# A change to a kernel

A Trainium2 kernel in Tile for eight cores. Each change is traced through the code before it is run; then its result is given, and at the end why.

## The reference

~~~python
import numpy as np
import jax
import jax.numpy as jnp
def _softmax(x, axis=-1):
    return jax.nn.softmax(x, axis=axis)
def _gelu(x):
    return jax.nn.gelu(x, approximate=True)
def _silu(x):
    return jax.nn.silu(x)
def _sigmoid(x):
    return jax.nn.sigmoid(x)
def _layernorm(x, axis=-1, eps=1e-05):
    m = jnp.mean(x, axis=axis, keepdims=True)
    v = jnp.var(x, axis=axis, keepdims=True)
    return (x - m) / jnp.sqrt(v + eps)
def _scatter_add(tgt, idx, src, axis=0):
    return tgt.at[idx].add(src)
def _segment_sum(src, seg, n):
    return jax.ops.segment_sum(src, seg, n)
kernel_name = 'mk_seq_preln_d1_jaxref_r2_1cf509'
def setup_float32(seed: int=0):
    np.random.seed(seed)
    _w = jnp.asarray
    def _L0_attn_setup():
        import jax, jax.numpy as jnp
        import numpy as np
        key = jax.random.key(0)
        ks = jax.random.split(key, 5)
        B, S, D = (2, 1024, 512)
        scale = 0.02
        return {'x': jax.random.normal(ks[0], (B, S, D), dtype=jnp.float32), 'q_proj_weight': jax.random.normal(ks[1], (D, D), dtype=jnp.float32) * scale, 'k_proj_weight': jax.random.normal(ks[2], (D, D), dtype=jnp.float32) * scale, 'v_proj_weight': jax.random.normal(ks[3], (D, D), dtype=jnp.float32) * scale, 'o_proj_weight': jax.random.normal(ks[4], (D, D), dtype=jnp.float32) * scale}
    _L0_attn_in = _L0_attn_setup()
    def _L0_ffn_setup():
        import jax, jax.numpy as jnp
        import numpy as np
        FP8_MAX = 448.0
        def quant_fp8(x):
            amax = jnp.max(jnp.abs(x)).astype(jnp.float32)
            scale = jnp.minimum(FP8_MAX / jnp.maximum(amax, 1e-12), FP8_MAX)
            x_fp8 = jnp.clip(x * scale, -FP8_MAX, FP8_MAX).astype(jnp.float8_e4m3fn)
            return (x_fp8, 1.0 / scale)
        key = jax.random.key(0)
        k1, k2, k3 = jax.random.split(key, 3)
        B, S, IN, OUT = (4, 4096, 512, 512)
        input = jax.random.normal(k1, (B, S, IN), dtype=jnp.float32)
        bound = 1.0 / np.sqrt(IN)
        weight = jax.random.uniform(k2, (OUT, IN), dtype=jnp.float32, minval=-bound, maxval=bound)
        bias = jax.random.uniform(k3, (OUT,), dtype=jnp.float32, minval=-bound, maxval=bound)
        return {'input': input, 'weight': weight, 'bias': bias}
    _L0_ffn_in = _L0_ffn_setup()
    _d = {'L0_attn_x': _L0_attn_in['x'], 'L0_attn_q_proj_weight': _L0_attn_in['q_proj_weight'], 'L0_attn_k_proj_weight': _L0_attn_in['k_proj_weight'], 'L0_attn_v_proj_weight': _L0_attn_in['v_proj_weight'], 'L0_attn_o_proj_weight': _L0_attn_in['o_proj_weight'], 'L0_ffn_weight': _L0_ffn_in['weight'], 'L0_ffn_bias': _L0_ffn_in['bias']}
    _x0 = _d['L0_attn_x']
    _d['L0_attn_x'] = jax.random.normal(jax.random.fold_in(jax.random.key(0), 1), (8, 1024, 512), dtype=_x0.dtype)
    del _x0
    return _d
def reference_float32(L0_attn_x, L0_attn_q_proj_weight, L0_attn_k_proj_weight, L0_attn_v_proj_weight, L0_attn_o_proj_weight, L0_ffn_weight, L0_ffn_bias):
    def _L0_attn_ref(x, q_proj_weight, k_proj_weight, v_proj_weight, o_proj_weight):
        import jax, jax.numpy as jnp
        import numpy as np
        num_heads = 16
        B, S, d_in = x.shape
        d_k = q_proj_weight.shape[0]
        head_size = d_k // num_heads
        def split_heads(t):
            return t.reshape(B, S, num_heads, head_size).transpose(0, 2, 1, 3)
        q = split_heads(jnp.einsum('bsd,kd->bsk', x, q_proj_weight))
        k = split_heads(jnp.einsum('bsd,kd->bsk', x, k_proj_weight))
        v = split_heads(jnp.einsum('bsd,kd->bsk', x, v_proj_weight))
        scale = jnp.float32(head_size) ** (-0.5)
        scores = jnp.einsum('bhtc,bhkc->bhtk', q, k) * scale
        causal = jnp.tril(jnp.ones((S, S), dtype=bool))
        scores = jnp.where(causal, scores, -jnp.inf)
        attn = jax.nn.softmax(scores, axis=-1)
        out = jnp.einsum('bhtk,bhkc->bhtc', attn, v)
        out = out.transpose(0, 2, 1, 3).reshape(B, S, d_k)
        return jnp.einsum('bsv,dv->bsd', out, o_proj_weight)
    def _L0_ffn_ref(input, weight, bias):
        import jax, jax.numpy as jnp
        import numpy as np
        FP8_MAX = 448.0
        def quant_fp8(x):
            amax = jnp.max(jnp.abs(x)).astype(jnp.float32)
            scale = jnp.minimum(FP8_MAX / jnp.maximum(amax, 1e-12), FP8_MAX)
            x_fp8 = jnp.clip(x * scale, -FP8_MAX, FP8_MAX).astype(jnp.float8_e4m3fn)
            return (x_fp8, 1.0 / scale)
        prev_shape = input.shape
        x2d = input.reshape(-1, weight.shape[1])
        w_fp8, w_scale = quant_fp8(weight)
        x_fp8, x_scale = quant_fp8(x2d)
        acc = jnp.matmul(x_fp8.astype(jnp.float32), w_fp8.astype(jnp.float32).T)
        out2d = (acc * (x_scale * w_scale) + bias).astype(jnp.bfloat16)
        out = out2d.reshape(*prev_shape[:-1], weight.shape[0]).astype(input.dtype)
        return out
    x = L0_attn_x
    x = x + _L0_attn_ref(_layernorm(x, axis=-1), L0_attn_q_proj_weight, L0_attn_k_proj_weight, L0_attn_v_proj_weight, L0_attn_o_proj_weight)
    x = x + _L0_ffn_ref(_layernorm(x, axis=-1), L0_ffn_weight, L0_ffn_bias)
    return x
_drawn_inputs = setup_float32
def setup_float32(seed=0):
    import zlib
    import numpy as np
    out = dict(_drawn_inputs(seed))
    spreads = {}
    factors = {'L0_attn_q_proj_weight': 8.0,
     'L0_attn_k_proj_weight': 8.0,
     'L0_attn_v_proj_weight': 2.849,
     'L0_attn_o_proj_weight': 2.816,
     'L0_ffn_bias': 4.124}
    for name, (base, spread) in spreads.items():
        noise = np.random.default_rng([zlib.crc32(name.encode()), seed]).standard_normal(out[name].shape)
        drawn = base * np.exp(spread * noise) if base else spread * noise
        out[name] = jnp.asarray(drawn.astype(out[name].dtype))
    for name, factor in factors.items():
        out[name] = (out[name] * factor).astype(out[name].dtype)
    return out
def setup_inputs():
    return {k: jnp.asarray(v).astype(jnp.bfloat16) for k, v in setup_float32(0).items()}
def reference(**inputs):
    out = reference_float32(**{k: v.astype(jnp.float32) for k, v in inputs.items()})
    return jax.tree.map(lambda v: v.astype(jnp.bfloat16), out)
~~~

## The kernel

This version passes the check below. Parts that the changes do not touch are left out, as marked.

~~~python
import functools
from contextlib import ExitStack
import ml_dtypes
import numpy as np
import concourse.bass as bass
from concourse import mybir
from concourse.libnrt import (
    PhysicalAddress,
    get_dma_mask_from_physical,
    logical_to_physical_core_id,
)
F32 = mybir.dt.float32
# ... lines 13 to 17 left out
AX = mybir.AxisListType
# ... lines 19 to 22 left out
SCALE = float(HD) ** -0.5
OFFSET = 65.0 / SCALE
# ... lines 25 to 38 left out
def kernel(tc, ins, outs):
    nc = tc.nc
    with tc.tile_pool(name="flag", bufs=1) as fpool:
# ... lines 42 to 46 left out
def _layer(tc, ins, outs, redo, exact):
# ... lines 48 to 59 left out
    with (
        tc.tile_pool(name="const" + tag, bufs=1) as const,
        tc.tile_pool(name="big" + tag, bufs=1) as big,
        tc.tile_pool(name="work" + tag, bufs=3) as work,
        tc.tile_pool(name="ptile" + tag, bufs=12) as ptile,
        tc.tile_pool(name="ps" + tag, bufs=5, space=bass.MemoryType.PSUM) as ps,
        tc.tile_pool(name="pbg" + tag, bufs=2, space=bass.MemoryType.PSUM) as pbg,
        tc.tile_pool(name="pav" + tag, bufs=1, space=bass.MemoryType.PSUM) as pav,
        ExitStack() as early_stack,
    ):
        early = early_stack.enter_context(tc.tile_pool(name="early" + tag, bufs=1))
        def inline(arr, name):
            d = nc.inline_tensor(arr.astype(ml_dtypes.bfloat16), name=f"{name}_c{tag}")
            t = const.tile([128, 128], BF16, name=name)
# ... lines 74 to 77 left out
        triT, triT_d = inline(np.where(low.T, 0.0, -1e30), "triT")
        identf_d = nc.inline_tensor(np.eye(128, dtype=np.float32), name=f"identf_c{tag}")
        identf = const.tile([128, 128], F32, name="identf")
        biasb = const.tile([128, 512], BF16, name="biasb")
        xs = early.tile([128, 8, 512], BF16, name="xs")
        x_r = x_d[0].rearrange("(t p) d -> p t d", p=128)
        wn = {nm: early.tile([128, 4, 512], BF16, name=f"wn_{nm}") for nm in "qkvof"}
        def load_w(nm):
            nc.sync.dma_start(out=wn[nm][:], in_=w_d[nm].rearrange("(c p) d -> p c d", p=128))
        for t in range(4):
            nc.sync.dma_start(out=xs[:, t], in_=x_r[:, t])
        nc.sync.dma_start(out=ident[:], in_=ident_d[:])
        load_w("q")
        load_w("k")
        nc.sync.dma_start(out=tri[:], in_=tri_d[:])
        nc.sync.dma_start(out=triT[:], in_=triT_d[:])
        load_w("v")
        nc.sync.dma_start(out=xs[:, 4:8], in_=x_r[:, 4:8])
        load_w("o")
        load_w("f")
        nc.sync.dma_start(out=identf[:], in_=identf_d[:])
        nc.sync.dma_start(out=biasb[:], in_=b_d[:].partition_broadcast(128))
        junk = const.tile([128, 512], BF16, name="junk")
        nc.gpsimd.memset(junk[:], 0.0)
        heads = const.tile([128, 4, 128], BF16, name="heads")
        nc.gpsimd.memset(heads[:], 0.0)
        for j in range(4):
            nc.gpsimd.memset(heads[32 * j : 32 * j + 32, j], 1.0)
        ones = const.tile([128, 128], BF16, name="ones")
        nc.vector.memset(ones[:], 1.0)
        onesf = const.tile([1, 128], F32, name="onesf")
        nc.vector.memset(onesf[:], 1.0)
        eps = const.tile([128, 1], F32, name="eps")
        nc.vector.memset(eps[:], 1e-5)
        nc.scalar.preload_act_table_set("natural_log_exp_and_others")
        xnT = early.tile([128, 4, 1024], BF16, name="xnT")
        wT = {nm: (big if nm == "f" else early).tile([128, 4, 512], BF16, name=f"wT_{nm}") for nm in "qkvof"}
        qT = early.tile([128, 4, 1024], BF16, name="qT")
        kT = early.tile([128, 4, 1024], BF16, name="kT")
        va = early.tile([128, 8, HEADS, 34], BF16, name="va")
        nc.vector.memset(va[:, :, :, 32:33], 1.0)
        x2 = big.tile([128, 8, 512], F32, name="x2")
        hT = big.tile([128, 4, 1024], BF16, name="hT")
        amax = const.tile([128, 13], F32, name="amax")
        nc.vector.memset(amax[:, 8:13], 1e-12)
        nmq = [const.tile([128, 4, 4, 32], BF16, name=f"nmq{i}") for i in range(2)]
        for i in range(2):
            nc.vector.memset(nmq[i][:], 0.0)
        flip = [0]
        def copy(out_ap, in_ap, eng=None):
            if eng is None:
                flip[0] ^= 1
                eng = "v" if flip[0] else "s"
            if eng == "v":
                nc.vector.tensor_copy(out=out_ap, in_=in_ap)
            else:
                nc.scalar.copy(out=out_ap, in_=in_ap)
        starting = [True]
        def bg_f32(name):
            if starting[0]:
                return ps.tile([128, 512], F32, name="s", tag="s")
            return pbg.tile([128, 512], F32, name=name, tag="bg")
        def bg_b16(name):
            if starting[0]:
                return ps.tile([128, 8, 128], BF16, name="s16", tag="s")
            return pbg.tile([128, 8, 128], BF16, name=name, tag="bg")
        def stats(src):
            st = work.tile([128, 6], F32, name="st", bufs=6)
# ... lines 146 to 156 stand in the diff
                dc, kc = 2 * half + j // 4, j % 4
# ... lines 158 to 168 stand in the diff
            )
        def xn_t(t, eng):
            p = bg_b16("px")
            for dc in range(4):
                nc.tensor.transpose(p[:, dc], xns[t][:, dc * 128 : (dc + 1) * 128], ident[:])
            copy(xnT[:, :, t * 128 : (t + 1) * 128], p[:, 0:4], eng)
        def proj_qk(nm, g, c, eng):
            p = bg_f32("pqk")
            for dc in range(4):
                nc.tensor.matmul(
                    p[:],
                    wT[nm][:, dc, g * 128 : (g + 1) * 128],
                    xnT[:, dc, c * 512 : (c + 1) * 512],
                    start=dc == 0,
                    stop=dc == 3,
                )
            copy((qT if nm == "q" else kT)[:, g, c * 512 : (c + 1) * 512], p[:], eng)
        def proj_v(t, eng):
            p = bg_f32("pv")
            for dc in range(4):
                nc.tensor.matmul(
                    p[:], xnT[:, dc, t * 128 : (t + 1) * 128], wT["v"][:, dc], start=dc == 0, stop=dc == 3
                )
            copy(va[:, t, :, 0:32], p[:].rearrange("p (h e) -> p h e", h=HEADS), eng)
        negs = {}
        NS = 64
        kd = [early.tile([128, 4, 128], BF16, name=f"kd{g}") for g in range(4)]
        def proj_k_first(g):
            p = bg_f32("pqk")
            for dc in range(4):
                nc.tensor.matmul(
                    p[:], wT["k"][:, dc, g * 128 : (g + 1) * 128], xnT[:, dc, 0:512], start=dc == 0, stop=dc == 3
                )
            nc.vector.tensor_tensor(
# ... lines 203 to 235 stand in the diff
            p3 = p[:].rearrange("p (h k) -> p h k", h=4)
            nc.tensor.matmul(p3, qT[:, g, 0:128], kd[g][:], start=True, stop=False)
            nc.tensor.matmul(
                p3, ident[:], tri[:].unsqueeze(1).to_broadcast([128, 4, 128]), start=False, stop=True
            )
# ... lines 241 to 249 stand in the diff
                for j in range(4):
                    r = 32 * j
                    for ch in range(nch):
                        w = 512 if ch < half else (qb + 1) * 128
                        p = bg_f32("pe")
                        nc.tensor.matmul(
                            p[:, 0:w],
                            qT[r : r + 32, g, q0 : q0 + 128],
                            kT[r : r + 32, g, ch * 512 : ch * 512 + w],
                            start=True,
                            stop=ch < half,
                            skip_group_check=True,
                        )
                        if ch == half:
                            nc.tensor.matmul(
                                p[:, w - 128 : w], ident[:], tri[:], start=False, stop=True, skip_group_check=True
                            )
                        nc.vector.tensor_reduce(out=mx[:, j, ch : ch + 1], in_=p[:, 0:w], axis=AX.X, op=ALU.max)
                m1 = work.tile([128, 4], F32, name="mxe1")
                nc.vector.tensor_reduce(out=m1[:], in_=mx[:, :, 0:nch], axis=AX.X, op=ALU.max)
                nc.vector.tensor_scalar(out=nm[:, qb, :, 0], in0=m1[:], scalar1=-1.0, scalar2=None, op0=ALU.mult)
        standin_max = exact_max if exact else sampled_max
        standin_first = (lambda g: None) if exact else first_max
        def standin_t(g, c, eng):
            nm = nmq[g % 2]
            pt = bg_b16("ptn")
            for qb in range(4):
                nc.tensor.transpose(pt[:, qb], nm[:, qb].rearrange("p h e -> p (h e)"), ident[:])
            negT = work.tile([128, 512], BF16, name="negT")
            copy(negT[:], pt[:, 0:4].rearrange("p a b -> p (a b)"), eng)
            negs[(g, c)] = negT
        last_mm = [None]
        avs = {}
        attn_cs = {}
        rinv = const.tile([128, 4, 4, 8], F32, name="rinv")
        def scores(g, c, kp):
            negT = negs[(g, c // 2)]
            n0 = (c % 2) * 256
            diag = kp == c
            w = 384 if diag else 512
            sp = [ps.tile([128, 512], F32, name="s", tag="s") for j in range(4)]
            for i in range(2):
                lo = 128 if diag and i else 0
                for j in range(4):
                    r = 32 * j
                    nc.tensor.matmul(
                        sp[j][:, 256 * i : 256 * (i + 1) - lo],
                        kT[r : r + 32, g, (2 * kp + i) * 128 : (2 * kp + i + 1) * 128],
                        qT[r : r + 32, g, c * 256 + lo : (c + 1) * 256],
                        start=i == 0,
                        stop=False,
                        skip_group_check=True,
                    )
            if diag:
                for i in range(2):
                    for j in range(4):
                        r = 32 * j
                        nc.tensor.matmul(
                            sp[j][:, 256 * i : 256 + 128 * i],
                            ones[r : r + 32, :],
                            negT[r : r + 32, n0 + 128 * i : n0 + 256],
                            start=False,
                            stop=False,
                            skip_group_check=True,
                        )
                for j in range(4):
                    last = nc.tensor.matmul(
                        sp[j][:].rearrange("p (a b) -> p a b", a=2)[:, :, 0:128],
# ... lines 318 to 321 left out
                        skip_group_check=True,
                    )
            else:
                for j in range(4):
                    r = 32 * j
                    last = nc.tensor.matmul(
                        sp[j][:].rearrange("p (a b) -> p a b", a=2),
                        ones[r : r + 32, :],
                        negT[r : r + 32, n0 : n0 + 256].unsqueeze(1).to_broadcast([32, 2, 256]),
                        start=False,
                        stop=True,
                        skip_group_check=True,
                    )
            last_mm[0] = last.ins
            pts = []
            for j in range(4):
                pt = ptile.tile([128, 512], BF16, name="pt")
                nc.scalar.activation(pt[:, 0:w], sp[j][:, 0:w], ACTF.Exp, scale=SCALE)
                pts.append(pt)
            return pts
        def av(g, c, kp, pts):
            diag = kp == c
            if kp == 0:
                avs[(g, c)] = pav.tile([128, 2, 4, 33], F32, name="av")
            acc = avs[(g, c)]
            for j in range(4):
                for i in range(2):
                    for qb in range(2):
                        if diag and i and not qb:
                            continue
                        o = 256 if diag and i else 256 * i + 128 * qb
                        nc.tensor.matmul(
                            acc[:, qb, j],
                            pts[j][:, o : o + 128],
                            va[:, 2 * kp + i, 4 * g + j, 0:33],
                            start=kp == 0 and j == 0 and i == 0 and qb == 0,
                            stop=diag and j == 3 and i == 1,
                            skip_group_check=True,
                        )
            if not diag:
                return
            rl = rinv[:, c, g].rearrange("p (b h) -> p b h", b=2)
            nc.vector.reciprocal(out=rl, in_=acc[:, :, :, 32])
            b0 = 2 * (c % 2)
            nc.vector.tensor_tensor(
                out=attn_cs[c // 2][:, b0 : b0 + 2, g * 128 : (g + 1) * 128].rearrange("p b (h e) -> p b h e", h=4),
                in0=acc[:, :, :, 0:32],
                in1=rl.unsqueeze(3).to_broadcast([128, 2, 4, 32]),
                op=ALU.mult,
            )
        aTs = {}
        pos = {}
        def post_t(c, qb, eng, dcs=range(4)):
            t = 4 * c + qb
            if t not in aTs:
                aTs[t] = work.tile([128, 4, 128], BF16, name="aT")
            p = bg_b16("pat")
            for i, dc in enumerate(dcs):
                nc.tensor.transpose(p[:, i], attn_cs[c][:, qb, dc * 128 : (dc + 1) * 128], ident[:])
            copy(aTs[t][:, dcs[0] : dcs[-1] + 1], p[:, 0 : len(dcs)], eng)
        def post_o(c, qb, dcs=range(4)):
            t = 4 * c + qb
            if t not in pos:
                pos[t] = ps.tile([128, 512], F32, name="s", tag="s") if t >= 6 else bg_f32("po")
            if t >= 6 and 0 in dcs:
                nc.tensor.matmul(pos[t][:], ident[:], xs[:, t], start=True, stop=False)
            for dc in dcs:
                nc.tensor.matmul(pos[t][:], aTs[t][:, dc], wT["o"][:, dc], start=dc == 0 and t < 6, stop=dc == 3)
        def post_x(c, qb):
            t = 4 * c + qb
# ... lines 392 to 403 stand in the diff
                nc.vector.scalar_tensor_tensor(
                    out=nb[:], in0=mv[:, 0:1], scalar=-1.0, in1=rs[:], op0=ALU.mult, op1=ALU.mult
                )
                nc.scalar.activation(h32[:], pos[t][:], ACTF.Identity, bias=nb[:], scale=rs[:])
            else:
                nc.vector.tensor_scalar(
                    out=h32[:], in0=x2[:, t], scalar1=mv[:, 0:1], scalar2=rs[:], op0=ALU.subtract, op1=ALU.mult
                )
            h16 = work.tile([128, 512], BF16, name="h16")
            h16s[t] = h16
            nc.gpsimd.tensor_copy(out=h16[:], in_=h32[:])
            nc.vector.tensor_reduce(
                out=amax[:, t : t + 1], in_=h32[:], axis=AX.X, op=ALU.max, apply_absolute_value=True
            )
            if not last:
                nc.gpsimd.tensor_tensor(out=x2[:, t], in0=x2[:, t], in1=biasb[:], op=ALU.add)
        def post_c(c, qb, eng):
            t = 4 * c + qb
            ph = bg_b16("ph")
            for dc in range(4):
                nc.tensor.transpose(ph[:, dc], h16s[t][:, dc * 128 : (dc + 1) * 128], ident[:])
            copy(hT[:, :, t * 128 : (t + 1) * 128], ph[:, 0:4], eng)
        def part_max(dst, col):
            p = bg_f32("pm")
            nc.tensor.transpose(p[0:1, 0:128], col, identf[:])
            nc.vector.tensor_reduce(out=dst, in_=p[0:1, 0:128], axis=AX.X, op=ALU.max)
        def quant_scale(sc, am):
            a = work.tile([1, 1], F32, name="qa")
            nc.vector.tensor_scalar(out=a[:], in0=am, scalar1=1e-12, scalar2=None, op0=ALU.max)
            nc.vector.reciprocal(out=a[:], in_=a[:])
            nc.vector.tensor_scalar(out=sc[:, 0:1], in0=a[:], scalar1=448.0, scalar2=448.0, op0=ALU.mult, op1=ALU.min)
            nc.vector.reciprocal(out=sc[:, 1:2], in_=sc[:, 0:1])
        def bcast(sc, name):
            p = bg_f32("pb")
            nc.tensor.matmul(p[:, 0:2], onesf[:], sc, start=True, stop=True)
            dst = const.tile([128, 2], F32, name=name)
            nc.vector.tensor_copy(out=dst[:], in_=p[:, 0:2])
            return dst
        def grid_step(dst, y, m, step):
            if step == 0:
                nc.vector.tensor_scalar(
                    out=m.bitcast(U16), in0=y.bitcast(U16), scalar1=0x7F80, scalar2=None, op0=ALU.bitwise_and
                )
            elif step == 1:
                nc.vector.tensor_scalar(out=m, in0=m, scalar1=2.0**-6, scalar2=24.0, op0=ALU.max, op1=ALU.mult)
            elif step == 2:
                nc.vector.tensor_tensor(out=y, in0=y, in1=m, op=ALU.add)
            else:
                nc.vector.tensor_tensor(out=dst, in0=y, in1=m, op=ALU.subtract)
        def round_grid(dst, y, m):
            for step in range(4):
                grid_step(dst, y, m, step)
        def warm(n):
            p = bg_f32("pw")
# ... lines 458 to 472 stand in the diff
        warm(1)
        xn_t(2, "s")
# ... lines 475 to 488 stand in the diff
        standin_t(0, 0, "v")
        starting[0] = False
        wsc1 = const.tile([1, 2], F32, name="wsc1")
        wq = early.tile([128, 4, 512], BF16, name="wq")
        wsc = []
        am4 = const.tile([128, 4], F32, name="am4")
        def ffn_w_part(kc):
# ... lines 496 to 504 stand in the diff
        def ffn_w_scale():
            wsc.append(bcast(wsc1[:], "wsc"))
        wy = early.tile([128, 4, 512], BF16, name="wy")
        wm = early.tile([128, 4, 512], BF16, name="wm")
        def ffn_w_op(half, step):
            h = slice(2 * half, 2 * half + 2)
            y, m = wy[:, h], wm[:, h]
            if step == 0:
                nc.vector.tensor_scalar(
                    out=y, in0=wn["f"][:, h], scalar1=wsc[0][:, 0:1], scalar2=448.0, op0=ALU.mult, op1=ALU.min
                )
            elif step == 1:
                nc.vector.tensor_scalar(out=y, in0=y, scalar1=-448.0, scalar2=None, op0=ALU.max)
            else:
                grid_step(wq[:, h], y, m, step - 2)
        P = functools.partial
# ... lines 521 to 571 stand in the diff
        prev = None
        for i, (g, c, kp) in enumerate(batches):
            if c // 2 not in attn_cs:
                attn_cs[c // 2] = work.tile([128, 4, 512], BF16, name="attn_c", bufs=2)
            cur = scores(g, c, kp)
            if prev is not None:
                av(*batches[i - 1], prev)
            with tc.issue_after(last_mm[0]):
# ... lines 580 to 601 stand in the diff
            for k, (lo, hi) in enumerate(((0, 120), (120, 128))):
                nc.vector.tensor_reduce(out=ext[:, i, k : k + 1], in_=rall[:, lo:hi], axis=AX.X, op=op)
        for i, (op, lim) in enumerate(((ALU.is_gt, LIMIT), (ALU.is_lt, 1.0 / LIMIT))):
            nc.vector.tensor_scalar(
                out=amax[:, 9 + 2 * i : 11 + 2 * i],
                in0=ext[:, i],
                scalar1=lim,
                scalar2=1e30,
# ... lines 610 to 615 stand in the diff
        part_max(mine[:], am1[:])
        every = const.tile([1, 8, 1], F32, name="every")
        for qb in (2, 3):
# ... lines 619 to 624 stand in the diff
            )
            cc.wait_inc(cc.sems[0], inc, acquire=[every[:]])
        pg = bg_f32("pg")
        nc.tensor.matmul(pg[:, 0:8], onesf[:], every[:].rearrange("p r f -> p (r f)"), start=True, stop=True)
        warm(6)
        xsc = const.tile([128, 2], F32, name="xsc")
        gam = const.tile([128, 1], F32, name="gam")
        nc.vector.tensor_reduce(out=gam[:], in_=pg[:, 0:8], axis=AX.X, op=ALU.max)
        nc.vector.reciprocal(out=gam[:], in_=gam[:])
        nc.vector.tensor_scalar(
            out=xsc[:, 0:1], in0=gam[:], scalar1=448.0, scalar2=448.0, op0=ALU.mult, op1=ALU.min
        )
        order.enter_context(tc.manual_schedule(engines={mybir.EngineType.DVE}))
        yo = big.tile([128, 8, 512], BF16, name="yo")
        pfs = {}
        def ffn_q(t):
            qx = work.tile([128, 4, 128], BF16, name="qx")
            src = hT[:, :, t * 128 : (t + 1) * 128]
            y = work.tile([128, 4, 128], BF16, name="fy")
            m = work.tile([128, 4, 128], BF16, name="fm")
            if t == 0:
                nc.vector.tensor_scalar(
                    out=y[:], in0=src, scalar1=xsc[:, 0:1], scalar2=448.0, op0=ALU.mult, op1=ALU.min
                )
                nc.vector.tensor_scalar(out=y[:], in0=y[:], scalar1=-448.0, scalar2=None, op0=ALU.max)
            else:
                ys = work.tile([128, 4, 128], BF16, name="fys")
                nc.scalar.activation(ys[:], src, ACTF.Copy, scale=xsc[:, 0:1])
                nc.vector.tensor_scalar(
                    out=y[:], in0=ys[:], scalar1=448.0, scalar2=-448.0, op0=ALU.min, op1=ALU.max
                )
            round_grid(qx[:], y[:], m[:])
            pfs[t] = bg_f32("pf")
            for dc in range(4):
                nc.tensor.matmul(pfs[t][:], qx[:, dc], wT["f"][:, dc], start=dc == 0, stop=dc == 3)
        def ffn_y(t):
            nc.vector.scalar_tensor_tensor(
                out=yo[:, t], in0=pfs[t][:], scalar=xsc[:, 1:2], in1=x2[:, t], op0=ALU.mult, op1=ALU.add
            )
        ffn_q(0)
        nc.vector.reciprocal(out=xsc[:, 1:2], in_=xsc[:, 0:1])
        nc.vector.tensor_tensor(out=xsc[:, 1:2], in0=xsc[:, 1:2], in1=wsc[0][:, 1:2], op=ALU.mult)
        ffn_y(0)
        for t in range(1, 8):
            ffn_q(t)
            if t > 1:
                ffn_y(t - 1)
        ffn_y(7)
        nc.vector.tensor_scalar(
            out=redo[:], in0=gam[0:1, :], scalar1=1e-4, scalar2=0.0, op0=ALU.is_ge, op1=ALU.is_equal
        )
        order.close()
        early_stack.close()
        late = early_stack.enter_context(tc.tile_pool(name="late" + tag, bufs=1))
        NP = 8
        TP = 8 // NP
        gat = [late.tile([128, 7, TP * 512], BF16, name=f"gat{i}") for i in range(NP)]
        o_r = out.rearrange("b (t p) d -> p b t d", p=128)
        with tc.collective(replica_groups=GROUPS, shared_outs=[g_[:] for g_ in gat], sems=NP, stream="gather" + tag if exact else None) as cc:
            for arm in tc.SwitchCoreId([mybir.EngineType.Pool, mybir.EngineType.SP], n=4 * NODE):
                rank, root, mask = _route(arm.node_id_4 & 1, arm.pa.phys)
                if rank == 0:
                    arrivals = _arrivals(arm.node_id_4 & 1, arm.pa.phys)
                    cc.wait_entry_barrier(synchronizes=[])
                    for i in range(NP):
                        nc.sync.dma_start(
                            out=o_r[:, 0, i * TP : (i + 1) * TP], in_=yo[:, i * TP : (i + 1) * TP]
                        )
# ... lines 693 to 708 left out
~~~

## The check

Each version is built for the chip and then run in the instruction-level simulator with its race detector on. The run must end, and the outputs must be finite and agree with the reference within bounds. A version can fail by a data race, a semaphore race, a deadlock, NaN or inf, wrong values, a read of memory that it has not written, or a refusal by the build. The simulator fills memory that was never written with NaN and refuses most reads of bytes that still belong to an earlier tile. Tile gives a tile its slot at its first write; tiles of one tag take their slots in the order in which the code first writes them, while other ready work may be reordered; a deadlock over slots is found when the kernel is built.

## Change 1, to the kernel above

~~~diff
--- before.py
+++ after.py
@@ -146,11 +146,13 @@
             nc.vector.bn_stats(out=st[:], in_=src)
             mv = work.tile([128, 2], F32, name="mv", bufs=6)
             nc.vector.bn_aggr(out=mv[:], in_=st[:])
+            return mv
+        def rstd(mv):
             ln = work.tile([128, 1], F32, name="ln", bufs=6)
             nc.scalar.activation(ln[:], mv[:, 1:2], ACTF.Ln, bias=eps[:])
             rs = work.tile([128, 1], F32, name="rs", bufs=6)
             nc.scalar.activation(rs[:], ln[:], ACTF.Exp, scale=-0.5)
-            return mv, rs
+            return rs
         def transpose_w(nm, src, half, eng):
             p = bg_b16("pw")
             for j in range(8):
@@ -158,11 +160,14 @@
                 nc.tensor.transpose(p[:, j], src[:, kc, dc * 128 : (dc + 1) * 128], ident[:])
             copy(wT[nm][:, 2 * half : 2 * half + 2].rearrange("p a (c k) -> p (a c) k", c=4), p[:], eng)
         xn_st = {}
+        xn_rs = {}
         def xn_s(t):
             xn_st[t] = stats(xs[:, t])
+        def xn_l(t):
+            xn_rs[t] = rstd(xn_st[t])
         xns = {}
         def xn_a(t):
-            mv, rs = xn_st[t]
+            mv, rs = xn_st[t], xn_rs[t]
             xns[t] = work.tile([128, 512], BF16, name="xn")
             nc.vector.tensor_scalar(
                 out=xns[t][:], in0=xs[:, t], scalar1=mv[:, 0:1], scalar2=rs[:], op0=ALU.subtract, op1=ALU.mult
@@ -203,33 +208,32 @@
                 out=kd[g][:], in0=p[:, 0:128].unsqueeze(1).to_broadcast([128, 4, 128]), in1=heads[:], op=ALU.mult
             )
             copy(kT[:, g, 0:512], p[:], "s")
-        def sampled_max(g, c):
+        def sampled_max(g, c, half):
             nm = nmq[g % 2]
-            for half in range(2):
-                p = bg_f32("pst")
-                for i in range(2):
-                    q0 = c * 512 + (2 * half + i) * 128
-                    nc.tensor.matmul(
-                        p[:, 4 * i * NS : 4 * (i + 1) * NS],
-                        qT[:, g, q0 : q0 + 128],
-                        kd[g][:, :, 0:NS],
-                        start=i == 0,
-                        stop=i == 1,
-                        skip_group_check=True,
-                    )
-                mx = work.tile([128, 2, 4], F32, name="mx")
-                nc.vector.tensor_reduce(
-                    out=mx[:], in_=p[:].rearrange("p (b h k) -> p b h k", h=4, b=2), axis=AX.X, op=ALU.max
-                )
-                lo = 1 if c == 0 and half == 0 else 0
-                nc.vector.tensor_scalar(
-                    out=nm[:, 2 * half + lo : 2 * half + 2, :, 0],
-                    in0=mx[:, lo:2],
-                    scalar1=-1.0,
-                    scalar2=-OFFSET,
-                    op0=ALU.mult,
-                    op1=ALU.add,
-                )
+            p = bg_f32("pst")
+            for i in range(2):
+                q0 = c * 512 + (2 * half + i) * 128
+                nc.tensor.matmul(
+                    p[:, 4 * i * NS : 4 * (i + 1) * NS],
+                    qT[:, g, q0 : q0 + 128],
+                    kd[g][:, :, 0:NS],
+                    start=i == 0,
+                    stop=i == 1,
+                    skip_group_check=True,
+                )
+            mx = work.tile([128, 2, 4], F32, name="mx")
+            nc.vector.tensor_reduce(
+                out=mx[:], in_=p[:].rearrange("p (b h k) -> p b h k", h=4, b=2), axis=AX.X, op=ALU.max
+            )
+            lo = 1 if c == 0 and half == 0 else 0
+            nc.vector.tensor_scalar(
+                out=nm[:, 2 * half + lo : 2 * half + 2, :, 0],
+                in0=mx[:, lo:2],
+                scalar1=-1.0,
+                scalar2=-OFFSET,
+                op0=ALU.mult,
+                op1=ALU.add,
+            )
         def first_max(g):
             nm = nmq[g % 2]
             p = bg_f32("pst")
@@ -241,9 +245,9 @@
             mx = work.tile([128, 4], F32, name="mx0")
             nc.vector.tensor_reduce(out=mx[:], in_=p3, axis=AX.X, op=ALU.max)
             nc.vector.tensor_scalar(out=nm[:, 0, :, 0], in0=mx[:], scalar1=-1.0, scalar2=None, op0=ALU.mult)
-        def exact_max(g, half):
+        def exact_max(g, half, part):
             nm = nmq[g % 2]
-            for qb in range(4):
+            for qb in (2 * part, 2 * part + 1):
                 q0 = half * 512 + qb * 128
                 mx = work.tile([128, 4, 2], F32, name="mxe")
                 nch = half + 1
@@ -392,12 +396,16 @@
             nc.vector.tensor_tensor(out=x2[:, t], in0=pos[t][:], in1=xs[:, t], op=ALU.add)
         h16s = {}
         x2_st = {}
+        x2_rs = {}
         def post_s(c, qb, last=False):
             t = 4 * c + qb
             x2_st[t] = stats(pos[t][:] if last else x2[:, t])
+        def post_l(c, qb):
+            t = 4 * c + qb
+            x2_rs[t] = rstd(x2_st[t])
         def post_b(c, qb, last=False):
             t = 4 * c + qb
-            mv, rs = x2_st[t]
+            mv, rs = x2_st[t], x2_rs[t]
             h32 = work.tile([128, 512], F32, name="h32")
             if last:
                 nb = work.tile([128, 1], F32, name="nb")
@@ -458,15 +466,17 @@
             for _ in range(n):
                 nc.tensor.matmul(p[:], junk[:, 0:128], junk[:], start=True, stop=True, skip_group_check=True)
         order = ExitStack()
-        order.enter_context(tc.manual_schedule(engines={mybir.EngineType.PE, mybir.EngineType.DVE}))
+        in_order = {mybir.EngineType.PE, mybir.EngineType.DVE, mybir.EngineType.Activation}
+        order.enter_context(tc.manual_schedule(engines=in_order))
         warm(8)
-        xn_s(0)
-        xn_s(1)
-        xn_s(2)
+        for t in range(3):
+            xn_s(t)
+            xn_l(t)
         xn_a(0)
         xn_t(0, "s")
         warm(1)
         xn_s(3)
+        xn_l(3)
         xn_a(1)
         xn_a(2)
         xn_t(1, "v")
@@ -475,14 +485,15 @@
         warm(1)
         xn_a(3)
         xn_t(3, "v")
-        for half in range(2):
-            transpose_w("q", wn["q"], half, "vs"[half])
-        for half in range(2):
-            transpose_w("k", wn["k"], half, "v")
+        transpose_w("q", wn["q"], 0, "v")
+        transpose_w("q", wn["q"], 1, "s")
+        transpose_w("k", wn["k"], 0, "v")
+        transpose_w("k", wn["k"], 1, "v")
         proj_qk("q", 0, 0, "s")
         proj_k_first(0)
         standin_first(0)
-        standin_max(0, 0)
+        for half in range(2):
+            standin_max(0, 0, half)
         transpose_w("v", wn["v"], 0, "s")
         transpose_w("v", wn["v"], 1, "s")
         proj_qk("q", 1, 0, "s")
@@ -496,9 +507,10 @@
             nc.vector.tensor_reduce(
                 out=am4[:, kc : kc + 1], in_=wn["f"][:, kc], axis=AX.X, op=ALU.max, apply_absolute_value=True
             )
+        am = const.tile([128, 1], F32, name="am")
         def ffn_w_amax():
-            am = work.tile([128, 1], F32, name="am")
             nc.vector.tensor_reduce(out=am[:], in_=am4[:], axis=AX.X, op=ALU.max)
+        def ffn_w_recip():
             wam = work.tile([1, 1], F32, name="wam")
             part_max(wam[:], am[:])
             quant_scale(wsc1, wam[:])
@@ -521,51 +533,55 @@
         bg = {}
         def put(b, *fns):
             bg.setdefault(b, []).extend(fns)
-        def st_max(g, c):
-            return P(standin_max, g, c)
+        def H(g, c, half):
+            return P(standin_max, g, c, half)
+        def QK(nm, g, c, eng):
+            return P(proj_qk, nm, g, c, eng)
         put(0, P(proj_k_first, 1), P(proj_v, 0, "s"), P(proj_v, 1, "s"), P(xn_s, 4))
-        put(1, P(standin_first, 1), st_max(1, 0), P(proj_v, 2, "s"), P(proj_qk, "q", 2, 0, "s"), P(xn_s, 5))
-        put(2, P(standin_t, 1, 0, "v"), P(proj_v, 3, "s"), P(xn_a, 4), P(xn_a, 5))
-        put(3, P(proj_k_first, 2), P(xn_t, 4, "v"), P(xn_s, 6), P(xn_s, 7))
-        put(4, P(standin_first, 2), st_max(2, 0), P(xn_t, 5, "v"))
-        put(5, P(standin_t, 2, 0, "v"), P(proj_qk, "q", 3, 0, "s"), P(xn_a, 6), P(xn_a, 7))
-        put(6, P(proj_k_first, 3), P(xn_t, 6, "v"))
-        put(7, P(standin_first, 3), st_max(3, 0), P(xn_t, 7, "v"), P(ffn_w_part, 0))
-        put(8, P(standin_t, 3, 0, "v"), P(proj_qk, "q", 0, 1, "s"))
-        put(9, P(proj_qk, "k", 0, 1, "s"), P(ffn_w_part, 1))
-        put(10, st_max(0, 1), P(transpose_w, "o", wn["o"], 0, "v"))
-        put(11, P(standin_t, 0, 1, "v"), P(transpose_w, "o", wn["o"], 1, "v"), P(ffn_w_part, 2))
-        put(12, P(proj_v, 4, "v"), P(ffn_w_part, 3))
-        put(13, P(proj_v, 5, "v"), ffn_w_amax)
-        put(14, P(proj_qk, "q", 1, 1, "v"))
-        put(15, P(proj_qk, "k", 1, 1, "v"), ffn_w_scale)
-        put(16, st_max(1, 1))
-        put(17, P(proj_v, 6, "v"))
-        put(18, P(standin_t, 1, 1, "v"), P(proj_v, 7, "v"))
+        put(1, P(standin_first, 1), P(xn_l, 4), P(proj_v, 2, "s"), H(1, 0, 0), QK("q", 2, 0, "s"), H(1, 0, 1))
+        put(1, P(xn_s, 5))
+        put(2, P(proj_v, 3, "s"), P(xn_l, 5), P(standin_t, 1, 0, "v"), P(xn_a, 4))
+        put(3, P(proj_k_first, 2), P(xn_t, 4, "v"), P(xn_a, 5), P(xn_s, 6))
+        put(4, P(standin_first, 2), P(xn_l, 6), QK("q", 3, 0, "s"), H(2, 0, 0), P(xn_t, 5, "v"), H(2, 0, 1))
+        put(4, P(xn_s, 7))
+        put(5, P(proj_k_first, 3), P(xn_l, 7), P(standin_t, 2, 0, "v"), P(xn_a, 6))
+        put(6, P(standin_first, 3), P(xn_t, 6, "v"), H(3, 0, 0), P(xn_a, 7))
+        put(7, H(3, 0, 1), P(xn_t, 7, "v"), QK("q", 0, 1, "s"), P(ffn_w_part, 0))
+        put(8, P(standin_t, 3, 0, "v"), QK("k", 0, 1, "s"), P(ffn_w_part, 1))
+        put(9, H(0, 1, 0), P(transpose_w, "o", wn["o"], 0, "s"), H(0, 1, 1), P(ffn_w_part, 2))
+        put(10, P(transpose_w, "o", wn["o"], 1, "v"), P(proj_v, 4, "s"), P(ffn_w_part, 3))
+        put(11, P(standin_t, 0, 1, "v"), P(proj_v, 5, "v"), ffn_w_amax)
+        put(12, ffn_w_recip, P(proj_v, 6, "v"))
+        put(13, P(proj_v, 7, "v"))
+        put(14, QK("q", 1, 1, "v"), ffn_w_scale)
+        put(15, QK("k", 1, 1, "v"))
+        put(16, H(1, 1, 0), P(post_t, 0, 0, "v"), H(1, 1, 1))
+        put(17, P(post_o, 0, 0), P(post_x, 0, 0), P(post_s, 0, 0))
+        put(18, P(standin_t, 1, 1, "v"), P(post_l, 0, 0), P(post_t, 0, 1, "v"))
+        put(19, P(post_o, 0, 1), P(post_x, 0, 1), P(post_b, 0, 0), P(post_s, 0, 1))
+        put(20, QK("q", 2, 1, "v"), P(post_l, 0, 1))
+        put(21, QK("k", 2, 1, "v"), P(post_b, 0, 1))
+        put(22, H(2, 1, 0), P(post_c, 0, 0, "v"), H(2, 1, 1))
+        put(23, P(post_t, 0, 2, "v"), P(post_c, 0, 1, "v"))
+        put(24, P(standin_t, 2, 1, "v"), P(post_o, 0, 2), P(post_x, 0, 2), P(post_s, 0, 2))
+        put(25, P(post_l, 0, 2))
+        put(26, P(post_b, 0, 2))
+        put(27, QK("q", 3, 1, "v"))
+        put(28, QK("k", 3, 1, "v"))
+        put(29, H(3, 1, 0), P(post_t, 0, 3, "v"), H(3, 1, 1))
+        put(30, P(post_o, 0, 3), P(post_x, 0, 3), P(post_s, 0, 3))
+        put(31, P(standin_t, 3, 1, "v"), P(post_l, 0, 3))
+        put(33, P(transpose_w, "f", wq, 0, "v"))
+        put(35, P(transpose_w, "f", wq, 1, "v"))
+        put(32, P(post_c, 0, 2, "v"), P(post_b, 0, 3))
+        put(34, P(post_c, 0, 3, "v"))
         for i in range(12):
-            put(17 + i, P(ffn_w_op, i // 6, i % 6))
-        put(19, P(post_t, 0, 0, "v"), P(post_t, 0, 1, "v"))
-        put(20, P(post_o, 0, 0), P(post_x, 0, 0), P(post_s, 0, 0))
-        put(21, P(proj_qk, "q", 2, 1, "v"))
-        put(22, P(proj_qk, "k", 2, 1, "v"), P(post_b, 0, 0))
-        put(23, st_max(2, 1))
-        put(24, P(post_c, 0, 0, "v"), P(post_t, 0, 2, "v"))
-        put(25, P(standin_t, 2, 1, "v"), P(post_o, 0, 1), P(post_x, 0, 1), P(post_s, 0, 1))
-        put(26, P(post_t, 0, 3, "v"))
-        put(27, P(post_b, 0, 1), P(post_o, 0, 2), P(post_x, 0, 2), P(post_s, 0, 2))
-        put(28, P(proj_qk, "q", 3, 1, "v"))
-        put(29, P(proj_qk, "k", 3, 1, "v"), P(post_b, 0, 2))
-        put(30, st_max(3, 1), P(post_c, 0, 1, "v"))
-        put(31, P(transpose_w, "f", wq, 0, "v"), P(post_c, 0, 2, "v"))
-        put(32, P(standin_t, 3, 1, "v"), P(post_o, 0, 3), P(post_x, 0, 3), P(post_s, 0, 3))
-        put(33, P(transpose_w, "f", wq, 1, "v"))
-        put(34, P(post_b, 0, 3))
-        put(36, P(post_t, 1, 0, "v"), P(post_t, 1, 1, "v"), P(post_c, 0, 3, "v"))
-        put(37, P(post_o, 1, 0), P(post_x, 1, 0), P(post_s, 1, 0))
-        put(38, P(post_o, 1, 1), P(post_x, 1, 1), P(post_s, 1, 1), P(post_b, 1, 0))
+            put(15 + i, P(ffn_w_op, i // 6, i % 6))
+        put(37, P(post_t, 1, 0, "v"), P(post_t, 1, 1, "v"))
+        put(38, P(post_o, 1, 0), P(post_x, 1, 0), P(post_s, 1, 0))
         for qb in (2, 3):
             put(39, P(post_t, 1, qb, "v", range(3)))
-        put(39, P(post_b, 1, 1))
+        put(39, P(post_l, 1, 0), P(post_o, 1, 1), P(post_x, 1, 1), P(post_s, 1, 1))
         batches = [
             (g, c, kp) for half in range(2) for g in range(4) for c in (2 * half, 2 * half + 1) for kp in range(c + 1)
         ]
@@ -580,22 +596,20 @@
                 for fn in bg.get(i, []):
                     fn()
             prev = cur
-        for qb in (2, 3):
-            post_o(1, qb, range(3))
+        post_o(1, 2, range(3))
         av(*batches[-1], prev)
+        post_l(1, 1)
+        post_o(1, 3, range(3))
+        post_b(1, 0)
         for qb in (2, 3):
             post_t(1, qb, "vs"[qb % 2], range(3, 4))
+        post_b(1, 1)
         for qb in (2, 3):
             post_o(1, qb, range(3, 4))
         for qb in (2, 3):
             post_s(1, qb, True)
         for qb in (2, 3):
-            post_b(1, qb, True)
-        warm(6)
-        for qb in (0, 1):
-            post_c(1, qb, "s")
-        order.close()
-        order.enter_context(tc.manual_schedule(engines={mybir.EngineType.PE}))
+            post_l(1, qb)
         ext = const.tile([128, 2, 2], F32, name="ext")
         rall = rinv[:].rearrange("p c g e -> p (c g e)")
         for i, op in enumerate((ALU.max, ALU.min)):
@@ -610,6 +624,11 @@
                 op0=op,
                 op1=ALU.mult,
             )
+        for qb in (2, 3):
+            post_b(1, qb, True)
+        warm(6)
+        for qb in (0, 1):
+            post_c(1, qb, "s")
         am1 = work.tile([128, 1], F32, name="am1")
         nc.vector.tensor_reduce(out=am1[:], in_=amax[:], axis=AX.X, op=ALU.max)
         mine = const.tile([1, 1], F32, name="mine")
@@ -619,6 +638,8 @@
             post_c(1, qb, "s")
         for qb in (2, 3):
             nc.vector.tensor_tensor(out=x2[:, 4 + qb], in0=pos[4 + qb][:], in1=biasb[:], op=ALU.add)
+        order.close()
+        order.enter_context(tc.manual_schedule(engines={mybir.EngineType.PE}))
         with tc.collective(replica_groups=GROUPS, shared_outs=[every[:]], sems=1, stream="amax" + tag if exact else None) as cc:
             inc = cc.remote_dma_broadcast_einops(
                 every[:], mine[:], remote_sem=cc.sems[0], repeat="R p f -> S p R f"
~~~

### Trace

1. Hunks in order.
- `stats` returns `mv`; new `rstd` writes `ln`, `rs` (work, bufs 6).
- New `xn_rs`, `xn_l`; `xn_a` reads both dicts.
- `sampled_max` does one half per call; `exact_max` gains `part`. Both touch `nmq[g % 2]` and one `bg` tile at a time.
- New `x2_rs`, `post_l`; `post_b` reads them.
- The manual order now covers PE, DVE and Activation; the prologue is respelled.
- `am` moves from `work` to `const`; `ffn_w_recip` is split off.
- The `put` table is rewritten.
- The tail is reordered (`post_l`, `post_b`, `ext`), and `order.close()` comes after the `x2` additions.

2. Batch numbers. Half 0 has c=0 (1 batch) and c=1 (2), so 3 per g and 12 in all. Half 1 has c=2 (3) and c=3 (4), so 7 per g and 28. Total 40: g=0..3 of half 1 start at 12, 19, 26, 33. `scores(i)` runs, then `av(i-1)`, then `bg[i]`.

3. Is any statistic read before it is made? Prologue: `xn_s(t)`, `xn_l(t)` for 0..2 precede `xn_a(0)`; `xn_l(3)` precedes `xn_a(3)`. In bg, t=4: s 0, l 1, a 2, t 3. t=5: 1, 2, 3, 4. t=6: 3, 4, 5, 6. t=7: 4, 5, 6, 7. At key 7 `xn_t(7)` stands before `QK("q", 0, 1)`, which reads `xnT` columns 512 to 1023. Every dictionary key and every byte exists first.

4. Do the stand-ins arrive? `standin_t(g,0)` for g=1,2,3 is at 2, 5, 8, before batches 3, 6, 9. Half 1 is at 11, 18, 24, 31, before 12, 19, 26, 33. Their inputs: g=1 has `proj_k_first` at 0, first and both H at 1, q from the prologue. g=2: q at 1, k at 3, H at 4. g=3: q at 4, k at 5, H at 6 and 7. Half 1: q/k at 7/8, 14/15, 20/21, 27/28 and H at 9, 16, 22, 29. Exact mode reads `kT` up to the same half, also produced by then; `H(g, c, half)` binds to `exact_max(g, half=c, part=half)`, covering qb 0,1 then 2,3.

5. Could one g overwrite another's `nmq`? `nmq[0]` is written by H(2,0) at 4 after `standin_t(0,0)` in the prologue, by H(0,1) at 9 after its transpose at 5, by H(2,1) at 22 after 11. `nmq[1]`: key 6 after 2, 16 after 8, 29 after 18. For c=0, half=0, `lo` is 1, so row 0 stays with `first_max`. Values unchanged.

6. V and weights. `proj_v` 0,1 at 0 precede av(0) at i=1; 2,3 at 1,2 precede av(2) at i=3; 4,5 at 10,11 precede av(14) at i=15; 6,7 at 12,13 precede av(18) at i=19. `wT["o"]` halves at 9 and 10 precede `post_o` at 17. For f: parts 7 to 10, amax 11, recip 12, `wsc.append` at 14, operations 15 to 26. `transpose_w` reads all four kc of `wq`, so even its first call needs both halves; it stands at 33, after 26.

7. Post steps, t=0: t 16, o/x/s 17, l 18, b 19, c 22. t=1: 18, 19, 20, 21, 23. t=2: 23, 24, 25, 26, 32. t=3: 29, 30, 31, 32, 34. t=4 needs attention of g=3, c=2, whose diagonal batch is 35, evacuated at i=36; `post_t` is at 37. t=5 follows with o/x/s at 39. For t=6,7 the first three chunks need only g=0..2, and chunk 3 is transposed after the last `av`. Each `post_l` precedes its `post_b`.

8. In-order Activation can deadlock if a slot is freed only by a later instruction. `pbg` has two slots; in the background work each `bg` tile is consumed by the reads next to it, and `pos[t]` for t<6 has `post_x` adjacent. The five `s` slots: batch 39 takes four, `pos[6]` a fifth freed by batch 38's Exp, `pos[7]` one freed by batch 39's Exp, already earlier on Activation. `aT` (3 slots): t=7 reuses t=4's, released by `post_o(1,0)` at 38, before 39. `mv`, `rs` (6): index 15 reuses index 9, t=1 of post, long finished. `av` (1) is freed by the diagonal's DVE reads before the next kp=0. `xn` and `negT` reuse entries three back, all consumed by then.

9. `h16` is the hard case: three slots, but t=4,5,6,7 are all written before `post_c(1,0)`. The writer of t=7 is `nc.gpsimd.tensor_copy`, which waits for the transposes of t=4. Does anything ahead of those transposes wait for it? PE has `warm(6)` and then `post_c(1,0)`, whose operands are `h16s[4]` and a `pbg` slot. Activation's `h32` for t=7 reuses t=4's `h32`, read by an earlier GpSimd copy and an earlier DVE reduction. The DVE `amax` reduction of t=7 reads `h32`, not `h16`. So the copy's wait ends, and `post_c(1,3)` comes after. No cycle.

10. Tail on DVE. `ext` now runs before the last two `post_b`; it reads `rinv`, complete with the last `av`, and writes `amax` columns 9 to 12. `post_b` writes 6 and 7; `am1` reduces afterwards. `part_max(mine)` waits on PE after two `post_c`, whose ACT copies follow the `h32` activations. The `x2` additions for t=6,7 read `pos` after stats and `post_b`. Tile's dependency tracking orders the shared banks; the Trainium skill's PSUM page makes any two engines in one bank and quadrant an error, and each of these tiles has its own bank. `order.close()` then re-entry with PE alone keeps the later state.

11. Operand legality: `am` is [128,1] fp32 in SBUF, written by DVE in `ffn_w_amax` at 11 and transposed with `identf` at 12. The Ln and Exp operands are unchanged; no GpSimd instruction gains a PSUM operand. Space grows by one [128,1] tile against one work tag removed.

12. Forecast: no fault is found. The riskiest access is the fourth `h16` under three in-order engines; it closes because its writer is on GpSimd and `post_c(1,0)` waits only for `h16s[4]`. The remaining doubt lies with left-out lines and the interplay of in-order queues.

Verdict before the run: it passes the check (chance of passing: 88 in 100).

### Result

The version passed the check.

## Why change 1 passed

A near version produced NaN or inf:

~~~text
concourse.bass_interp.WorkerFailure: Worker process crashed during simulation: 1 (exit code 1), 2 (exit code 1), 3 (exit code 1), 4 (exit code 1), 5 (exit code 1), 6 (exit code 1), 7 (exit code 1), 8 (exit code 1)
Worker 1 raised bass_rust.NonfiniteError: pw_1934 has 65536 nan elements, 50%
(The other workers' errors are in this exception's `raised`, and on stderr.)
~~~

From that version to this one:

~~~diff
--- before.py
+++ after.py
@@ -565,5 +565,5 @@
         put(23, P(post_t, 0, 2, "v"), P(post_c, 0, 1, "v"))
         put(24, P(standin_t, 2, 1, "v"), P(post_o, 0, 2), P(post_x, 0, 2), P(post_s, 0, 2))
-        put(25, P(transpose_w, "f", wq, 0, "v"), P(post_l, 0, 2))
+        put(25, P(post_l, 0, 2))
         put(26, P(post_b, 0, 2))
         put(27, QK("q", 3, 1, "v"))
@@ -571,5 +571,7 @@
         put(29, H(3, 1, 0), P(post_t, 0, 3, "v"), H(3, 1, 1))
         put(30, P(post_o, 0, 3), P(post_x, 0, 3), P(post_s, 0, 3))
-        put(31, P(standin_t, 3, 1, "v"), P(post_l, 0, 3), P(transpose_w, "f", wq, 1, "v"))
+        put(31, P(standin_t, 3, 1, "v"), P(post_l, 0, 3))
+        put(33, P(transpose_w, "f", wq, 0, "v"))
+        put(35, P(transpose_w, "f", wq, 1, "v"))
         put(32, P(post_c, 0, 2, "v"), P(post_b, 0, 3))
         put(34, P(post_c, 0, 3, "v"))
~~~

The easiest place to break was the transpose of the quantized FFN weight. `put(15 + i, P(ffn_w_op, i // 6, i % 6))` spreads twelve operations over keys 15 to 26. Only step 5 writes `wq`, through `grid_step`: `wq[:, 0:2]` at key 20 and `wq[:, 2:4]` at key 26. `transpose_w` runs `dc, kc = 2 * half + j // 4, j % 4`, so either of its halves reads all four `kc`. `half` there picks `dc`, while in `ffn_w_op` it picks `kc`. `put(33, P(transpose_w, "f", wq, 0, "v"))` stands after key 26, so every byte is written.

The near version called that first transpose at key 25. Its reads of `wq[:, 2:4]` are traced before the write at key 26, so no dependency can put the write first. With `kc` 2 and 3 unwritten, four of the eight blocks of `bg_b16("pw")` are NaN: 4 × 128 × 128 = 65536 of 131072, the message's 65536 and 50%. `warm` also names a tile "pw", but that one has 65536 elements in all, so 50% excludes it. The near version's second transpose, at key 31, already followed key 26. The deciding rule comes from the code's order and the checker's NaN fill.

On a chip. No chip run of this version is shown, and a pass in the simulator leaves that open.

The trace in hindsight. The forecast was right. Step 6 decided it: it states that `transpose_w` reads all four `kc`, so "even its first call needs both halves", and places it at 33, after 26. The near version breaks exactly that. Recounted, the keys, batch numbers and slot reuses of steps 2 to 9 stand.

Step 10 is false in "makes any two engines in one bank and quadrant an error": the Trainium skill's PSUM page says only accesses at the same time collide. Step 11's "Space grows" is wrong too: the `am` tag it drops from `work` had three slots (`bufs=3`), and one `const` tile replaces them.

Step 12 ranks the fourth `h16` as riskiest, but the starting version also wrote all four before `post_c(1,0)`. The pass settles, for the checker, the in-order Activation queue of steps 8 and 9; the claim there that the orders cannot cycle leaned partly on the builder's handling of the unlisted GpSimd queue.

To carry over. When background work is rescheduled by key, compare each consumer's key with the last write of every slice it reads; a `half` argument may index different axes in producer and consumer.
